# A change to a kernel

A Trainium2 kernel in raw Bass. Each change is traced through the code before it is run; then its result is given, and at the end why.

## The inputs

From the reference program:

~~~python
kernel_name = 'mk_lm_tower_d1_tok_ids1024_r4_026ec1'
~~~

The reference program's inputs, by name, type and shape:

~~~text
x: int32 [2, 1024]
L0_tok_domain_map: int32 [50257]
L0_tok_emb_table: float32 [50257, 256]
L0_tok_W_exp: float32 [8, 32, 256]
L0_tok_W_proj: float32 [8, 256, 32]
L0_attn_Wqkv_w: float32 [768, 256]
L0_attn_Wqkv_b: float32 [768]
L0_attn_out_w: float32 [256, 256]
L0_attn_out_b: float32 [256]
L0_attn_W_static: float32 [16, 16, 16]
L0_attn_Lambda_raw: float32 [16, 16, 16]
L0_attn_Gamma: float32 [16, 16, 16]
L0_ffn_weight: float32 [256, 256]
L0_ffn_bias: float32 [256]
~~~

## The kernel

This version passes the check below. Parts that the changes do not touch are left out, as marked.

~~~python
from contextlib import ExitStack
import numpy as np
import concourse.bass as bass
from concourse import mybir
from concourse.alu_op_type import AluOpType as ALU
F32 = mybir.dt.float32
BF16 = mybir.dt.bfloat16
I32 = mybir.dt.int32
ACT = mybir.ActivationFunctionType
AX = mybir.AxisListType
P = 128
BATCH, SEQ, DIM, HEADS, HD = 2, 1024, 256, 16, 16
TOKENS = BATCH * SEQ
NTILE = TOKENS // P
T = 512
TT = T // P
NC = TOKENS // T
KD = DIM // P
HG = HEADS * HD // P
UNITS = HG * HD
NB = 4
NA = HD // NB
PARTS = 3
NDOM, EXP = 8, 32
ROUND = 12582912.0
QMAX, QEPS, LNEPS = 127.0, 1e-8, 1e-5
LAG = 8
LEAD = 4
NVR, NVG, NU, NZ = 2, 4, 4, 8
FRONT, BACK, OWN = 1, -1, 0
PE_PLAN = [(0, OWN, "q", 1), (5, BACK, "attn", 0), (5.5, BACK, "attn", 1), (7, FRONT, "base_t", 0),
# ... lines 32 to 53 stand in the diff
        for tau, kind, name, half in plan:
            c = phase + kind
            if 0 <= c < NC:
                when = tau + phase * UNITS + lead
                at.setdefault(int(when // 1), []).append((when, name, c, half))
    for tau, name, half in setup:
# ... lines 60 to 72 stand in the diff
        hg, m = divmod(n, HD)
        return c, n, hg, m % NA, m // NA
    with ExitStack() as ctx:
        def sb(name, shape, dt=F32):
            return ctx.enter_context(nc.sbuf_tensor(name, shape, dt))
        def ps(name, shape, dt=F32):
            return ctx.enter_context(nc.psum_tensor(name, shape, dt))
        def sem(name):
            return ctx.enter_context(nc.semaphore(name))
        ids_sb = sb("ids_sb", [P, NTILE], I32)
        wexp = sb("wexp", [P, KD, NDOM * EXP])
        wproj = sb("wproj", [P, KD, DIM])
        wq = sb("wq", [P, KD, DIM])
        wk = sb("wk", [P, KD, DIM])
        wv = sb("wv", [P, KD, DIM])
        wo = sb("wo", [P, HG, DIM])
        wf = sb("wf", [P, KD, DIM])
        wf_parts = sb("wf_parts", [P, PARTS, KD, DIM], BF16)
        bq = sb("bq", [P, HG])
        bk = sb("bk", [P, HG])
        bk4 = sb("bk4", [P, HG])
# ... lines 94 to 106 stand in the diff
        rnd = sb("rnd", [P, 1])
        rnd_neg = sb("rnd_neg", [P, 1])
        dom_i = sb("dom_i", [P, NTILE], I32)
        dom_f = sb("dom_f", [P, NTILE])
        tok = sb("tok", [P, NTILE, DIM])
        emb_t = sb("emb_t", [P, KD, T])
        act_t = sb("act_t", [P, KD, T])
        masked = sb("masked", [P, TT, DIM])
        tmp_f = sb("tmp_f", [P, TT, DIM])
        tmp_b = sb("tmp_b", [P, TT, DIM])
# ... lines 117 to 123 stand in the diff
        vg = sb("vg", [P, NVG, T])
        uu = sb("uu", [P, NU, T])
        state = sb("state", [P, UNITS, T])
        zz = sb("zz", [P, NZ, T])
        bn = sb("bn", [P, 2, TT, 6])
        mv = sb("mv", [P, 2, TT, 2])
        ve = sb("ve", [P, 2, TT])
        sd = sb("sd", [P, 2, TT])
        nr = sb("nr", [P, 2, 4, TT])
        rstd = sb("rstd", [P, 2, TT])
        nmr = sb("nmr", [P, 2, TT])
        am = sb("am", [P, TT])
        xs = sb("xs", [P, TT])
        xinv = sb("xinv", [P, TT])
        wam = sb("wam", [P, KD])
        ws = sb("ws", [P, KD])
        winv = sb("winv", [P, KD])
        vr_ps = ps("vr_ps", [P, NVR, T])
        q_ps = ps("q_ps", [P, HG, T])
        y_ps = ps("y_ps", [P, T])
        scr = ps("scr", [P, 2, T])
        r_ps = ps("r_ps", [P, T])
        scr_two = [scr[:, i, :].rearrange("p (b d) -> p b d", b=2) for i in range(2)]
        scr_bf = [scr[:, i, 0:T // 2].bitcast(BF16).rearrange("p (k t) -> p k t", k=KD) for i in range(2)]
        s_ids = sem("s_ids")
        s_w_tok, s_w_tok2, s_w_qkv, s_w_unit, s_w_back = (sem(n) for n in ("s_w_tok", "s_w_tok2", "s_w_qkv", "s_w_unit", "s_w_back"))
        s_base = [sem(f"s_base{c}") for c in range(NC)]
        s_dom = [sem(f"s_dom{c}") for c in range(NC)]
        s_const = sem("s_const")
        s_cast = sem("s_cast")
        s_sig = sem("s_sig")
        s_ret = sem("s_ret")
        s_full = [sem("s_full0"), sem("s_full1")]
        s_free = [sem("s_free0"), sem("s_free1")]
        s_var = [sem("s_var1"), sem("s_var2")]
# ... lines 159 to 169 stand in the diff
        s_stored = sem("s_stored")
        s_vr = sem("s_vr")
        s_vg = sem("s_vg")
        s_u = sem("s_u")
        s_scan = sem("s_scan")
# ... lines 175 to 180 stand in the diff
            bank, before = use[name, c, h]
            eng.wait_ge(s_full[bank], before + 1)
            return bank
        def taken(eng, name, c, h):
            bank, before = use[name, c, h]
            eng.wait_ge(s_free[bank], before + 1)
        block = ctx.enter_context(nc.Block())
        @block.sync
        def _(sp):
            sp.dma_start(ids_sb[:], ids).then_inc(s_ids, 16)
            for dst, src in ((idf, ident), (wexp, w_exp), (domcol, dom_of_col)):
                sp.dma_start(dst[:], src).then_inc(s_w_tok, 16)
            sp.dma_start(wproj[:], w_proj).then_inc(s_w_tok2, 16)
            for dst, src in ((wv, w_v), (bv, b_v), (wk, w_k), (bk, b_k), (wq, w_q), (bq, b_q)):
# ... lines 195 to 211 stand in the diff
                    sp.dma_start(out_v[2 * c + h], tok[:, TT * c + 2 * h:TT * c + 2 * h + 2, :]).then_inc(s_stored, 16)
            move_v(0)
            for c in range(1, NC):
                if c >= 2:
                    store(c - 2)
                move_v(c)
            store(NC - 2)
            store(NC - 1)
            sp.wait_ge(s_stored, 16 * 2 * NC)
        @block.gpsimd
        def _(pool):
            pool.wait_ge(s_ids, 16)
            def gather(c, t):
                ix = bass.IndirectOffsetOnAxis(ap=ids_sb[:, TT * c + t:TT * c + t + 1], axis=0)
                pool.indirect_dma_start(tok[:, TT * c + t, :], None, table, ix).then_inc(s_base[c], 16)
            def domain(c, t):
# ... lines 228 to 241 stand in the diff
                    pool.wait_ge(s_w_back, 80)
# ... lines 243 to 249 stand in the diff
                    if n == 0:
                        taken(pool, "k", c, 0)
                        taken(pool, "k", c, 1)
                    pool.wait_ge(s_vg, slot + 1)
                    if slot >= NU:
                        pool.wait_ge(s_scan, slot - NU + 1)
                    pool.tensor_tensor(uu[:, slot % NU, :], vg[:, slot % NVG, :], kk[:, c % 2, hg, :],
                                       ALU.mult).then_inc(s_u, 1)
                for name, c, h in pool_at.get(slot, []):
                    stage[name](c, h)
        @block.scalar
        def _(act):
            act.wait_ge(s_w_tok, 48)
# ... lines 263 to 269 stand in the diff
            act.activation(bk4[:], bk[:], ACT.Copy, scale=0.25).then_inc(s_cast, 1)
            act.wait_ge(s_cast, 4)
            def evacuate(name, dst, reader):
                def step(c, h):
                    bank = filled(act, name, c, h)
                    if c >= 1 and reader:
                        filled(act, reader[0], c - 1, h if reader[1] is None else reader[1])
# ... lines 277 to 303 stand in the diff
                    act.wait_ge(s_u, UNITS * (c - 1))
                act.activation(kk[:, c % 2, hg, :], scr[:, bank, :], ACT.Identity, bias=bk4[:, hg:hg + 1],
                               scale=HD ** -0.5).then_inc(s_free[bank], 1)
            def y(c, hg):
                act.wait_ge(s_y, (UNITS * c + HD * (hg + 1)) // NA)
                if c >= 1:
                    filled(act, "attn", c - 1, 1)
                act.activation(y_t[:, hg, :], y_ps[:], ACT.Copy).then_inc(s_yt, 1)
            def sqrt(n):
                def step(c, _):
                    act.wait_ge(s_var[n], c + 1)
                    act.activation(sd[:, n, :], ve[:, n, :], ACT.Sqrt).then_inc(s_sqrt[n], 1)
                return step
            def xhat(n, dst):
                def step(c, _):
                    if n == 0 and c >= 1:
                        filled(act, "xhat_t", c - 1, 1)
                    act.wait_ge(s_rstd[n], c + 1)
                    for t in range(TT):
                        last = act.activation(dst[:, t, :], tok[:, TT * c + t, :], ACT.Identity,
                                              bias=nmr[:, n, t:t + 1], scale=rstd[:, n, t:t + 1])
                    last.then_inc(s_xhat[n], 1)
                return step
            def quant(c, _):
                act.wait_ge(s_amax, c + 1)
                for t in range(TT):
                    last = act.activation(tmp_b[:, t, :], tmp_b[:, t, :], ACT.Identity, bias=rnd[:],
                                          scale=xinv[:, t:t + 1])
                last.then_inc(s_cast, 1)
                act.wait_ge(s_cast, 5 + c)
                if c >= 1:
                    filled(act, "xq_t", c - 1, 1)
                act.activation(xq[:], tmp_b[:], ACT.Identity, bias=rnd_neg[:]).then_inc(s_xq, 1)
            def xq_evac(c, h):
                bank = filled(act, "xq_t", c, h)
                if c >= 1:
# ... lines 340 to 345 stand in the diff
                    last = act.activation(wf[:, k_, :], wf[:, k_, :], ACT.Identity, bias=rnd[:],
                                          scale=winv[:, k_:k_ + 1])
                last.then_inc(s_wq, 1)
            def w_hi(*_):
                for k_ in range(KD):
                    bank = filled(act, "w_t", 0, k_)
                    last = act.activation(wf_parts[:, 0, k_, :], scr[:, bank, 0:DIM], ACT.Copy)
                last.then_inc(s_wq, 1)
            def w_mid(*_):
                taken(act, "w_t", 0, 0)
                taken(act, "w_t", 0, 1)
# ... lines 357 to 365 stand in the diff
                    if slot >= NVG:
                        act.wait_ge(s_u, slot - NVG + 1)
                    n = slot % UNITS
                    act.activation(vg[:, slot % NVG, :], vr_ps[:, slot % NVR, :], ACT.Copy,
                                   scale=gam_sb[:, n:n + 1]).then_inc(s_vg, 1)
                for name, c, h in act_at.get(slot, []):
                    stage[name](c, h)
        @block.vector
        def _(dve):
            chain = [0]
            def link(ins):
                chain[0] += 1
# ... lines 378 to 380 left out
            dve.memset(rnd_neg[:], -ROUND).then_inc(s_const, 1)
            dve.wait_ge(s_sig, 1)
            dve.tensor_scalar(r_ps[:, 0:UNITS], lam_sb[:], -1.0, 1.0, ALU.mult, ALU.add).then_inc(s_ret, 1)
            def mask(c, h):
                if h == 0:
                    dve.wait_ge(s_dom[c], 16 * TT)
                    link(dve.tensor_copy(dom_f[:, TT * c:TT * c + TT], dom_i[:, TT * c:TT * c + TT]))
                bank = filled(dve, "expand", c, h)
                if c >= 1:
                    filled(dve, "masked_t", c - 1, h)
                for i in range(2):
                    t = 2 * h + i
# ... lines 393 to 403 stand in the diff
                    if h == 0:
                        return
                    link(last)
                    for t in range(TT):
                        last = dve.bn_aggr(mv[:, n, t, :], bn[:, n, t, :])
                    link(last)
                    dve.tensor_scalar(ve[:, n, :], mv[:, n, :, 1], LNEPS, None, ALU.add).then_inc(s_var[n], 1)
                return step
            def rsqrt(n):
                def step(c, _):
                    dve.wait_ge(s_sqrt[n], c + 1)
                    r0, sq, vs, fix = (nr[:, n, i, :] for i in range(4))
                    link(dve.reciprocal(r0, sd[:, n, :]))
                    link(dve.tensor_tensor(sq, r0, r0, ALU.mult))
                    link(dve.tensor_tensor(vs, sq, ve[:, n, :], ALU.mult))
                    link(dve.tensor_scalar(fix, vs, -0.5, 1.5, ALU.mult, ALU.add))
                    link(dve.tensor_tensor(rstd[:, n, :], r0, fix, ALU.mult))
                    dve.scalar_tensor_tensor(nmr[:, n, :], mv[:, n, :, 0], -1.0, rstd[:, n, :], ALU.mult,
                                             ALU.mult).then_inc(s_rstd[n], 1)
                return step
            def amax(c, _):
                dve.wait_ge(s_xhat[1], c + 1)
                link(dve.tensor_reduce(am[:], tmp_b[:], AX.X, ALU.max, apply_absolute_value=True))
                link(dve.tensor_scalar(xs[:], am[:], QEPS, 1.0 / QMAX, ALU.max, ALU.mult))
                dve.reciprocal(xinv[:], xs[:]).then_inc(s_amax, 1)
            def finish(c, h):
                bank = filled(dve, "ffn", c, h)
                if h == 0:
                    dve.wait_ge(s_h2b, c + 1)
                for i in range(2):
                    t = 2 * h + i
# ... lines 435 to 440 stand in the diff
                link(dve.tensor_scalar(ws[:], wam[:], QEPS, 1.0 / QMAX, ALU.max, ALU.mult))
                dve.reciprocal(winv[:], ws[:]).then_inc(s_wq, 1)
            def w_deq(*_):
                dve.wait_ge(s_wq, 2)
                for k_ in range(KD):
                    last = dve.tensor_scalar(wf[:, k_, :], wf[:, k_, :], -ROUND, ws[:, k_:k_ + 1], ALU.add, ALU.mult)
                last.then_inc(s_wq, 1)
            def w_res(*_):
                dve.wait_ge(s_wq, 4)
                for k_ in range(KD):
                    bank = filled(dve, "w_t", 0, k_)
                    dve.tensor_tensor(wf[:, k_, :], scr[:, bank, 0:DIM], wf_parts[:, 0, k_, :], ALU.subtract)\
                       .then_inc(s_free[bank], 1)
            def w_lo(*_):
                dve.wait_ge(s_wq, 5)
                dve.tensor_tensor(wf_parts[:, 2], wf[:], wf_parts[:, 1], ALU.subtract).then_inc(s_wq, 1)
            def scan(g):
                c, n, hg, a, b = unit(g)
                dve.wait_ge(s_u, g + 1)
                start = 0.0 if c % (SEQ // T) == 0 else state[:, n, T - 1:T]
                dve.tensor_tensor_scan(state[:, n, :], r_ps[:, n:n + 1].to_broadcast([P, T]), uu[:, g % NU, :],
                                       start, ALU.mult, ALU.add).then_inc(s_scan, 1)
            def product(g):
# ... lines 464 to 476 stand in the diff
                if 0 <= slot < NC * UNITS:
# ... lines 478 to 485 stand in the diff
        def _(pe):
            def scratch(name, c, h):
                bank, before = use[name, c, h]
                if before:
                    pe.wait_ge(s_free[bank], before)
                return bank
            def transposes(name, src, wait, ident_, view):
                def step(c, h):
                    bank = scratch(name, c, h)
                    wait(c, h)
                    for i in range(2):
                        for k_ in range(KD):
                            last = pe.transpose(view[bank][:, k_, P * i:P * i + P],
                                                src(c, 2 * h + i)[:, P * k_:P * k_ + P], ident_[:])
                    last.then_inc(s_full[bank], 1)
                return step
            def token_major(name, weight):
                def step(c, h):
                    bank = scratch(name, c, h)
                    if (name, c, h) == ("corr", 0, 0):
                        pe.wait_ge(s_cast, 3)
                    for i in range(2):
# ... lines 508 to 514 stand in the diff
                def step(c, hg):
                    bank = scratch(name, c, hg)
                    if c == 0:
                        pe.wait_ge(s_w_qkv, 96)
                    for k_ in range(KD):
                        last = pe.matmul(scr[:, bank, :], weight[:, k_, P * hg:P * hg + P], act_t[:, k_, :],
# ... lines 521 to 536 stand in the diff
                bank = scratch("ffn", c, h)
                if c == 0:
                    pe.wait_ge(s_wq, 6)
                taken(pe, "xq_t", c, h)
                for i in range(2):
                    t = 2 * h + i
                    for n in range(PARTS * KD):
                        p, k_ = n // KD, n % KD
                        last = pe.matmul(scr_two[bank][:, i, :], xq_t[:, k_, P * t:P * t + P], wf_parts[:, p, k_, :],
                                         start=(n == 0), stop=(n == PARTS * KD - 1))
                last.then_inc(s_full[bank], 1)
            def w_t(_, k_):
                bank = scratch("w_t", 0, k_)
                pe.wait_ge(s_wq, 3)
                for o in range(KD):
                    last = pe.transpose(scr[:, bank, P * o:P * o + P], wf[:, o, P * k_:P * k_ + P], idf[:])
                last.then_inc(s_full[bank], 1)
            stage = {"base_t": transposes("base_t", lambda c, t: tok[:, TT * c + t, :],
                                          lambda c, h: pe.wait_ge(s_base[c], 16 * TT), idf, scr_two),
                     "expand": token_major("expand", wexp),
                     "masked_t": transposes("masked_t", lambda c, t: masked[:, t, :],
                                            lambda c, h: taken(pe, "expand", c, h), idf, scr_two),
# ... lines 559 to 565 stand in the diff
            operand = {"expand": "base_t", "corr": "masked_t", "v": "xhat_t", "k": "xhat_t", "q": "xhat_t"}
# ... lines 567 to 573 stand in the diff
                  .then_inc(s_vr, 1)
            def collect(g):
# ... lines 576 to 585 stand in the diff
                if slot == 0:
                    pe.wait_ge(s_cast, 4)
                if 0 <= slot < NC * UNITS:
                    spread(slot)
                g = slot - LAG - NA + 1
                if g >= 0 and g % NA == 0 and g < NC * UNITS:
                    collect(g)
                for name, c, h in pe_at.get(slot, []):
                    if name in ("v", "k", "q"):
                        taken(pe, operand[name], c, 0)
                        taken(pe, operand[name], c, 1)
                    elif name in operand:
                        taken(pe, operand[name], c, h)
                    stage[name](c, h)
def kernel(**inputs):
    import concourse.bacc as _bacc
    from concourse.bass_utils import run_bass_kernel_spmd as _run
    def halves(m):
        return m.reshape(KD, P, -1).transpose(1, 0, 2)
    g = {k: np.asarray(v) for k, v in inputs.items()}
    rows = np.arange(DIM).reshape(HG, P // HD, NA, NB).transpose(0, 2, 1, 3).reshape(-1)
    w_qkv, b_qkv = g["L0_attn_Wqkv_w"], g["L0_attn_Wqkv_b"]
    def per_unit(m):
        m = m.reshape(HG, P // HD, NA, NB, HD).transpose(1, 4, 0, 3, 2)
        return m.reshape(P, UNITS)
    h8 = np.arange(P) // HD
    sel_v = np.zeros((PARTS, P // HD, NB, NB, P), np.float32)
    sel_y = np.zeros((P, NB, P // HD, NB), np.float32)
    for b in range(NB):
# ... lines 615 to 622 stand in the diff
        "table": g["L0_tok_emb_table"],
        "w_exp": halves(g["L0_tok_W_exp"].reshape(NDOM * EXP, DIM).T),
        "w_proj": halves(g["L0_tok_W_proj"].transpose(0, 2, 1).reshape(NDOM * EXP, DIM)),
        "w_q": halves(w_qkv[:DIM].T),
        "w_k": halves(w_qkv[DIM:2 * DIM].T),
        "w_v": halves(w_qkv[2 * DIM:][rows].T),
        "b_q": b_qkv[:DIM].reshape(HG, P).T,
        "b_k": b_qkv[DIM:2 * DIM].reshape(HG, P).T,
# ... lines 631 to 644 stand in the diff
    nc = _bacc.Bacc("TRN2", target_bir_lowering=False, num_devices=1)
    args = {}
    for name, a in arrays.items():
        arrays[name] = a = np.ascontiguousarray(a)
        args[name] = nc.dram_tensor(f"in_{name}", a.shape, mybir.dt.from_np(a.dtype), kind="ExternalInput").ap()
    out = nc.dram_tensor("out_h", (BATCH, SEQ, DIM), F32, kind="ExternalOutput").ap()
    tower_kernel(nc, out=out, **args)
    r = _run(nc, [{f"in_{name}": a for name, a in arrays.items()}], core_ids=[0])
    return r.results[0]["out_h"]
~~~

## The check

Each version is built for the chip and then run in the instruction-level simulator with its race detector on. The run must end, and the outputs must be finite and agree with the reference within bounds. A version can fail by a data race, a semaphore race, a deadlock, NaN or inf, wrong values, a read of memory that it has not written, or a refusal by the build. The simulator fills memory that was never written with NaN and refuses most reads of bytes that still belong to an earlier tile.

## Change 1, to the kernel above

~~~diff
--- before.py
+++ after.py
@@ -32,22 +32,22 @@
            (7.5, FRONT, "base_t", 1), (8.5, FRONT, "expand", 0), (9.2, FRONT, "expand", 1), (10, BACK, "xq_t", 0),
            (10.5, BACK, "xq_t", 1), (12, BACK, "ffn", 0), (12.5, BACK, "ffn", 1), (13, FRONT, "masked_t", 0),
            (13.5, FRONT, "masked_t", 1), (14.5, FRONT, "corr", 0), (15.2, FRONT, "corr", 1), (18, FRONT, "xhat_t", 0),
-           (18.5, FRONT, "xhat_t", 1), (19.5, FRONT, "v", 0), (20.5, FRONT, "v", 1), (21.5, FRONT, "k", 0),
-           (22.5, FRONT, "k", 1), (23.5, FRONT, "q", 0)]
-ACT_PLAN = [(1, OWN, "q", 1), (4, BACK, "y", 1), (6.4, BACK, "sqrt2", 0), (7.3, BACK, "xhat2", 0),
+           (18.5, FRONT, "xhat_t", 1), (19.5, FRONT, "v", 0), (20.1, FRONT, "v", 1), (21, FRONT, "v_less", 0), (21.2, FRONT, "v_less", 1), (22, FRONT, "v_less2", 0),
+           (22.2, FRONT, "v_less2", 1), (22.5, FRONT, "k", 0), (23.5, FRONT, "k", 1), (24.5, FRONT, "q", 0)]
+ACT_PLAN = [(1, OWN, "q", 1), (4, BACK, "y", 1), (5.5, BACK, "attn", 0), (6, BACK, "attn", 1), (6.4, BACK, "sqrt2", 0), (7.3, BACK, "xhat2", 0),
             (7.5, FRONT, "base_t", 0), (8, FRONT, "base_t", 1), (9, BACK, "quant", 0), (10.5, BACK, "xq_t", 0),
             (11, BACK, "xq_t", 1), (13.8, FRONT, "masked_t", 0), (14.2, FRONT, "masked_t", 1),
-            (16.4, FRONT, "sqrt1", 0), (17.3, FRONT, "xhat", 0), (18.5, FRONT, "xhat_t", 0),
-            (19, FRONT, "xhat_t", 1), (20, OWN, "y", 0), (20.4, FRONT, "v", 0), (21, FRONT, "v", 1),
-            (21.5, FRONT, "v_hi", 0), (22.2, FRONT, "k", 0), (23.4, FRONT, "k", 1), (23.6, FRONT, "v_mid", 0),
-            (24.5, FRONT, "q", 0)]
-DVE_PLAN = [(6, BACK, "attn", 0), (6.3, BACK, "attn", 1), (7, BACK, "rstd2", 0), (8, BACK, "amax", 0),
+            (15, FRONT, "corr", 0), (15.6, FRONT, "corr", 1), (16.4, FRONT, "sqrt1", 0), (17.3, FRONT, "xhat", 0), (18.5, FRONT, "xhat_t", 0),
+            (19, FRONT, "xhat_t", 1), (20, OWN, "y", 0), (20.4, FRONT, "v_hi", 0), (21, FRONT, "v_hi", 1),
+            (21.5, FRONT, "v_mid", 0), (22, FRONT, "v_mid", 1), (22.5, FRONT, "v_lo", 0), (23, FRONT, "v_lo", 1), (23.2, FRONT, "k", 0), (24.4, FRONT, "k", 1),
+            (25.5, FRONT, "q", 0)]
+DVE_PLAN = [(6, BACK, "stat2", 0), (6.3, BACK, "stat2", 1), (7, BACK, "rstd2", 0), (8, BACK, "amax", 0),
             (9.3, FRONT, "mask", 0), (9.8, FRONT, "mask", 1), (13, BACK, "out", 0), (13.4, BACK, "out", 1),
-            (15.2, FRONT, "corr", 0), (16, FRONT, "corr", 1), (17, FRONT, "rstd1", 0)]
-POOL_PLAN = [(-30, FRONT, "gather", 0), (-29, FRONT, "gather", 1), (-28, FRONT, "gather", 2), (-27, FRONT, "gather", 3), (-25, FRONT, "domain", 0), (-24, FRONT, "domain", 1), (-23, FRONT, "domain", 2), (-22, FRONT, "domain", 3), (9, BACK, "bias", 0), (22, FRONT, "v_res", 0), (24, FRONT, "v_lo", 0)]
+            (15.2, FRONT, "stat1", 0), (16, FRONT, "stat1", 1), (17, FRONT, "rstd1", 0)]
+POOL_PLAN = [(-30, FRONT, "gather", 0), (-29, FRONT, "gather", 1), (-28, FRONT, "gather", 2), (-27, FRONT, "gather", 3), (-25, FRONT, "domain", 0), (-24, FRONT, "domain", 1), (-23, FRONT, "domain", 2), (-22, FRONT, "domain", 3), (9, BACK, "bias", 0)]
 PE_SETUP = [(5, "w_t", 0), (5.5, "w_t", 1)]
-ACT_SETUP = [(4, "w_round", 0), (6, "w_hi", 0), (9, "w_mid", 0)]
-DVE_SETUP = [(3, "w_amax", 0), (5, "w_deq", 0), (7, "w_res", 0), (10, "w_lo", 0)]
+ACT_SETUP = [(10, "bo_hi", 0), (12, "bo_mid", 0), (14, "bo_lo", 0), (4, "w_round", 0), (6, "w_hi", 0), (9, "w_mid", 0)]
+DVE_SETUP = [(11, "bo_less", 0), (13, "bo_less2", 0), (3, "w_amax", 0), (5, "w_deq", 0), (7, "w_res", 0), (10, "w_lo", 0)]
 def calendar(plan, setup, lead):
     at = {}
     for phase in range(-1, NC + 1):
@@ -60,13 +60,13 @@
         at.setdefault(int(tau + lead), []).append((tau + lead, name, 0, half))
     return {slot: [entry[1:] for entry in sorted(todo)] for slot, todo in at.items()}
 def tower_kernel(nc, ids, domain_map, table, w_exp, w_proj, w_q, w_k, w_v, b_q, b_k, b_v, w_o, b_o,
-                 static, lam, gam, w_f, b_f, dom_of_col, ident, first_row, sel_v, sel_y, out):
+                 static, lam, gam, w_f, b_f, dom_of_col, ident, first_rows, sel_v, sel_y, out):
     pe_at = calendar(PE_PLAN, PE_SETUP, LEAD)
     act_at = calendar(ACT_PLAN, ACT_SETUP, LEAD)
     dve_at = calendar(DVE_PLAN, DVE_SETUP, 0)
     pool_at = calendar(POOL_PLAN, [], 0)
     SLOTS = range(-3 * UNITS, (NC + 1) * UNITS)
-    uses = [key for slot in SLOTS for key in pe_at.get(slot, [])]
+    uses = [key for slot in SLOTS for key in pe_at.get(slot, []) if not key[0].startswith("v_less")]
     use = {key: (n % 2, n // 2) for n, key in enumerate(uses)}
     def unit(g):
         c, n = divmod(g, UNITS)
@@ -94,13 +94,17 @@
         bv = sb("bv", [P, HG])
         bo = sb("bo", [P, DIM])
         bf = sb("bf", [P, DIM])
-        wst = sb("wst", [P, UNITS])
+        wst = sb("wst", [P, HG, P])
         lam_sb = sb("lam_sb", [P, UNITS])
         gam_sb = sb("gam_sb", [P, UNITS])
         domcol = sb("domcol", [P, NDOM * EXP])
         idf = sb("idf", [P, P])
         idb = sb("idb", [P, P], BF16)
-        row0 = sb("row0", [P, P])
+        rows32 = sb("rows32", [PARTS * 32, P])
+        rows = sb("rows", [PARTS * 32, P], BF16)
+        bo_part = sb("bo_part", [P, PARTS - 1, DIM], BF16)
+        bo_rows = sb("bo_rows", [PARTS * 32, DIM], BF16)
+        neg_idb = sb("neg_idb", [P, P], BF16)
         selv32 = sb("selv32", [PARTS * 32, NB, P])
         selv = sb("selv", [PARTS * 32, NB, P], BF16)
         sely = sb("sely", [P, NB, 32])
@@ -117,7 +121,7 @@
         xq = sb("xq", [P, TT, DIM], BF16)
         xq_t = sb("xq_t", [P, KD, T], BF16)
         kk = sb("kk", [P, 2, HG, T])
-        vv = sb("vv", [P, HG, T])
+        q_sb = sb("q_sb", [P, HG, T])
         v_part = [sb(f"v_part{p}", [P, HG, T], BF16) for p in range(PARTS)]
         v_rows = sb("v_rows", [PARTS * 32, 2, HG, NA, T], BF16)
         y_t = sb("y_t", [P, HG, T])
@@ -159,11 +163,11 @@
         s_sqrt = [sem("s_sqrt1"), sem("s_sqrt2")]
         s_rstd = [sem("s_rstd1"), sem("s_rstd2")]
         s_xhat = [sem("s_xhat1"), sem("s_xhat2")]
-        s_vhi = sem("s_vhi")
-        s_vres = sem("s_vres")
-        s_vmid = sem("s_vmid")
-        s_vlo = sem("s_vlo")
-        s_vrows = sem("s_vrows")
+        s_v = sem("s_v")
+        s_vleft_hi = sem("s_vleft_hi")
+        s_vleft = sem("s_vleft")
+        s_vpart = [sem("s_vhi"), sem("s_vmid")]
+        s_vrows = [sem(f"s_vrows{p}") for p in range(PARTS)]
         s_amax = sem("s_amax")
         s_xq = sem("s_xq")
         s_h2b = sem("s_h2b")
@@ -175,6 +179,7 @@
         s_z = sem("s_z")
         s_y = sem("s_y")
         s_yt = sem("s_yt")
+        s_bo = sem("s_bo")
         s_wq = sem("s_wq")
         s_dve = sem("s_dve")
         def filled(eng, name, c, h):
@@ -195,17 +200,21 @@
                 sp.dma_start(dst[:], src).then_inc(s_w_qkv, 16)
             for dst, src in ((lam_sb, lam), (gam_sb, gam), (wst, static), (selv32, sel_v), (sely, sel_y)):
                 sp.dma_start(dst[:], src).then_inc(s_w_unit, 16)
-            for dst, src in ((wf, w_f), (wo, w_o), (bo, b_o), (row0, first_row), (bf, b_f)):
+            for dst, src in ((wf, w_f), (wo, w_o), (bo, b_o), (rows32, first_rows), (bf, b_f)):
                 sp.dma_start(dst[:], src).then_inc(s_w_back, 16)
             out_v = out.rearrange("b (c t p) d -> (b c) p t d", c=2 * SEQ // T, p=P)
             def move_v(c):
                 if c >= 2:
                     sp.wait_ge(s_vr, UNITS * (c - 1))
-                for p, ready in enumerate((s_vhi, s_vmid, s_vlo)):
-                    sp.wait_ge(ready, c + 1)
+                for p in range(PARTS):
+                    if p < PARTS - 1:
+                        sp.wait_ge(s_vpart[p], HG * (c + 1))
+                    else:
+                        taken(sp, "v", c, 0)
+                        taken(sp, "v", c, 1)
                     for a in range(NA):
                         sp.dma_start(v_rows[32 * p:32 * p + 32, c % 2, :, a, :],
-                                     v_part[p][32 * a:32 * a + 32, :, :]).then_inc(s_vrows, 16)
+                                     v_part[p][32 * a:32 * a + 32, :, :]).then_inc(s_vrows[p], 16)
             def store(c):
                 for h in range(2):
                     taken(sp, "ffn", c, h)
@@ -228,14 +237,6 @@
                 ix = bass.IndirectOffsetOnAxis(ap=ids_sb[:, TT * c + t:TT * c + t + 1], axis=0)
                 pool.indirect_dma_start(dom_i[:, TT * c + t:TT * c + t + 1], None, domain_map, ix)\
                     .then_inc(s_dom[c], 16)
-            def v_res(c, _):
-                pool.wait_ge(s_vhi, c + 1)
-                pool.tensor_tensor(vv[:], vv[:], v_part[0][:], ALU.subtract).then_inc(s_vres, 1)
-            def v_lo(c, _):
-                pool.wait_ge(s_vmid, c + 1)
-                if c >= 1:
-                    pool.wait_ge(s_vrows, 16 * PARTS * NA * c)
-                pool.tensor_tensor(v_part[2][:], vv[:], v_part[1][:], ALU.subtract).then_inc(s_vlo, 1)
             def bias(c, _):
                 pool.wait_ge(s_xhat[1], c + 1)
                 if c == 0:
@@ -243,7 +244,7 @@
                 h = tok[:, TT * c:TT * c + TT, :]
                 pool.tensor_tensor(h, h, bf[:].rearrange("p (o d) -> p o d", o=1).to_broadcast([P, TT, DIM]),
                                    ALU.add).then_inc(s_h2b, 1)
-            stage = {"gather": gather, "domain": domain, "v_res": v_res, "v_lo": v_lo, "bias": bias}
+            stage = {"gather": gather, "domain": domain, "bias": bias}
             for slot in SLOTS:
                 if 0 <= slot < NC * UNITS:
                     c, n, hg, a, b = unit(slot)
@@ -263,7 +264,8 @@
             act.activation(idb[:], idf[:], ACT.Copy).then_inc(s_cast, 1)
             act.wait_ge(s_w_unit, 80)
             act.activation(lam_sb[:], lam_sb[:], ACT.Sigmoid).then_inc(s_sig, 1)
-            act.activation(selv[:], selv32[:], ACT.Copy).then_inc(s_cast, 1)
+            act.activation(selv[:], selv32[:], ACT.Copy)
+            act.activation(neg_idb[:], idf[:], ACT.Copy, scale=-1.0).then_inc(s_cast, 1)
             act.wait_ge(s_w_tok2, 16)
             act.activation(wproj[:], wproj[:], ACT.Copy, scale=0.1).then_inc(s_cast, 1)
             act.wait_ge(s_w_qkv, 96)
@@ -277,27 +279,28 @@
                     act.activation(dst[:, :, T // 2 * h:T // 2 * (h + 1)], scr_two[bank], ACT.Copy)\
                        .then_inc(s_free[bank], 1)
                 return step
+            def residual(name):
+                def step(c, h):
+                    bank = filled(act, name, c, h)
+                    act.activation(tok[:, TT * c + 2 * h:TT * c + 2 * h + 2, :], scr_two[bank], ACT.Copy)\
+                       .then_inc(s_free[bank], 1)
+                return step
             def q(c, hg):
                 bank = filled(act, "q", c, hg)
                 if c >= 1:
-                    act.wait_ge(s_z, UNITS * (c - 1) + HD * (hg + 1))
+                    act.wait_ge(s_y, (UNITS * (c - 1) + HD * (hg + 1)) // NA)
+                act.activation(q_sb[:, hg, :], scr[:, bank, :], ACT.Identity, bias=bq[:, hg:hg + 1])
                 act.activation(q_ps[:, hg, :], scr[:, bank, :], ACT.Identity, bias=bq[:, hg:hg + 1])\
                    .then_inc(s_free[bank], 1)
-            def v(c, hg):
-                bank = filled(act, "v", c, hg)
-                if c >= 1 and hg == 0:
-                    act.wait_ge(s_vlo, c)
-                act.activation(vv[:, hg, :], scr[:, bank, :], ACT.Identity, bias=bv[:, hg:hg + 1])\
-                   .then_inc(s_free[bank], 1)
-            def v_hi(c, _):
-                taken(act, "v", c, 0)
-                taken(act, "v", c, 1)
-                if c >= 1:
-                    act.wait_ge(s_vrows, 16 * PARTS * NA * c)
-                act.activation(v_part[0][:], vv[:], ACT.Copy).then_inc(s_vhi, 1)
-            def v_mid(c, _):
-                act.wait_ge(s_vres, c + 1)
-                act.activation(v_part[1][:], vv[:], ACT.Copy).then_inc(s_vmid, 1)
+            def v_part_of(p):
+                def step(c, hg):
+                    bank, _ = use["v", c, hg]
+                    act.wait_ge((s_v, s_vleft_hi, s_vleft)[p], HG * c + hg + 1)
+                    if c >= 1 and hg == 0:
+                        act.wait_ge(s_vrows[p], 16 * NA * c)
+                    act.activation(v_part[p][:, hg, :], scr[:, bank, :], ACT.Identity, bias=bv[:, hg:hg + 1])\
+                       .then_inc(s_free[bank] if p == PARTS - 1 else s_vpart[p], 1)
+                return step
             def k(c, hg):
                 bank = filled(act, "k", c, hg)
                 if c >= 2:
@@ -340,6 +343,18 @@
                     filled(act, "ffn", c - 1, h)
                 act.activation(xq_t[:, :, T // 2 * h:T // 2 * (h + 1)], scr_bf[bank], ACT.Copy)\
                    .then_inc(s_free[bank], 1)
+            def bo_hi(*_):
+                act.wait_ge(s_w_back, 80)
+                act.activation(rows[:], rows32[:], ACT.Copy)
+                act.activation(bo_part[:, 0, :], bo[:], ACT.Copy).then_inc(s_bo, 1)
+            def bo_mid(*_):
+                act.wait_ge(s_bo, 2)
+                act.activation(bo_rows[0:32, :], bo_part[0:32, 0, :], ACT.Copy)
+                act.activation(bo_rows[32:64, :], bo[32:64, :], ACT.Copy)
+                act.activation(bo_part[:, 1, :], bo[:], ACT.Copy).then_inc(s_bo, 1)
+            def bo_lo(*_):
+                act.wait_ge(s_bo, 4)
+                act.activation(bo_rows[64:96, :], bo[64:96, :], ACT.Copy).then_inc(s_bo, 1)
             def w_round(*_):
                 act.wait_ge(s_wq, 1)
                 for k_ in range(KD):
@@ -357,9 +372,10 @@
                 act.activation(wf_parts[:, 1], wf[:], ACT.Copy).then_inc(s_wq, 1)
             stage = {"base_t": evacuate("base_t", emb_t, ("corr", None)), "masked_t": evacuate("masked_t", emb_t, None),
                      "xhat_t": evacuate("xhat_t", act_t, ("q", 1)),
-                     "q": q, "v": v, "v_hi": v_hi, "v_mid": v_mid, "k": k, "y": y, "sqrt1": sqrt(0),
+                     "corr": residual("corr"), "attn": residual("attn"),
+                     "q": q, "v_hi": v_part_of(0), "v_mid": v_part_of(1), "v_lo": v_part_of(2), "k": k, "y": y, "sqrt1": sqrt(0),
                      "sqrt2": sqrt(1), "xhat": xhat(0, tmp_f), "xhat2": xhat(1, tmp_b), "quant": quant,
-                     "xq_t": xq_evac, "w_round": w_round, "w_hi": w_hi, "w_mid": w_mid}
+                     "xq_t": xq_evac, "w_round": w_round, "bo_hi": bo_hi, "bo_mid": bo_mid, "bo_lo": bo_lo, "w_hi": w_hi, "w_mid": w_mid}
             for slot in SLOTS:
                 if 0 <= slot < NC * UNITS:
                     act.wait_ge(s_vr, slot + 1)
@@ -393,11 +409,8 @@
                     last = dve.scalar_tensor_tensor(masked[:, t, :], domcol[:], dom_f[:, TT * c + t:TT * c + t + 1],
                                                     scr_two[bank][:, i, :], ALU.is_equal, ALU.mult)
                 last.then_inc(s_free[bank], 1)
-            def residual(n, name):
+            def stats(n, name):
                 def step(c, h):
-                    bank = filled(dve, name, c, h)
-                    x = tok[:, TT * c + 2 * h:TT * c + 2 * h + 2, :]
-                    dve.tensor_tensor(x, x, scr_two[bank], ALU.add).then_inc(s_free[bank], 1)
                     taken(dve, name, c, h)
                     for t in (2 * h, 2 * h + 1):
                         last = dve.bn_stats(bn[:, n, t, :], tok[:, TT * c + t, :])
@@ -435,6 +448,12 @@
                     x = tok[:, TT * c + t, :]
                     last = dve.scalar_tensor_tensor(x, scr_two[bank][:, i, :], xs[:, t:t + 1], x, ALU.mult, ALU.add)
                 last.then_inc(s_free[bank], 1)
+            def bo_less(*_):
+                dve.wait_ge(s_bo, 1)
+                dve.tensor_tensor(bo[:], bo[:], bo_part[:, 0, :], ALU.subtract).then_inc(s_bo, 1)
+            def bo_less2(*_):
+                dve.wait_ge(s_bo, 3)
+                dve.tensor_tensor(bo[:], bo[:], bo_part[:, 1, :], ALU.subtract).then_inc(s_bo, 1)
             def w_amax(*_):
                 dve.wait_ge(s_w_back, 80)
                 link(dve.tensor_reduce(wam[:], wf[:], AX.X, ALU.max, apply_absolute_value=True))
@@ -464,13 +483,13 @@
                 c, n, hg, a, b = unit(g)
                 if n % HD == 0:
                     taken(dve, "q", c, hg)
-                dve.wait_ge(s_scan, g + 1)
+                dve.wait_ge(s_scan, g + 2)
                 if g >= NZ:
-                    dve.wait_ge(s_y, (g - NZ) // NA + 1)
-                dve.scalar_tensor_tensor(zz[:, g % NZ, :], state[:, n, :], wst[:, n:n + 1], q_ps[:, hg, :], ALU.add,
-                                         ALU.mult).then_inc(s_z, 1)
-            stage = {"mask": mask, "corr": residual(0, "corr"), "rstd1": rsqrt(0), "attn": residual(1, "attn"),
-                     "rstd2": rsqrt(1), "amax": amax, "out": finish, "w_amax": w_amax, "w_deq": w_deq,
+                    dve.wait_ge(s_y, (g + 1 - NZ) // NA + 1)
+                q = q_ps[:, hg, :].rearrange("p (o t) -> p o t", o=1).to_broadcast([P, 2, T])
+                dve.tensor_tensor(zz[:, g % NZ:g % NZ + 2, :], state[:, n:n + 2, :], q, ALU.mult).then_inc(s_z, 1)
+            stage = {"mask": mask, "stat1": stats(0, "corr"), "rstd1": rsqrt(0), "stat2": stats(1, "attn"),
+                     "rstd2": rsqrt(1), "amax": amax, "out": finish, "w_amax": w_amax, "bo_less": bo_less, "bo_less2": bo_less2, "w_deq": w_deq,
                      "w_res": w_res, "w_lo": w_lo}
             dve.wait_ge(s_w_tok, 48)
             for slot in SLOTS:
@@ -478,8 +497,8 @@
                     if slot == 0:
                         dve.wait_ge(s_ret, 1)
                     scan(slot)
-                if 0 < slot <= NC * UNITS:
-                    product(slot - 1)
+                if 2 < slot <= NC * UNITS + 1 and slot % 2:
+                    product(slot - 3)
                 for name, c, h in dve_at.get(slot, []):
                     stage[name](c, h)
         @block.tensor
@@ -508,7 +527,9 @@
                         t = 2 * h + i
                         for k_ in range(KD):
                             last = pe.matmul(scr_two[bank][:, i, :], emb_t[:, k_, P * t:P * t + P], weight[:, k_, :],
-                                             start=(k_ == 0), stop=(k_ == KD - 1))
+                                             start=(k_ == 0), stop=(k_ == KD - 1 and name == "expand"))
+                        if name == "corr":
+                            last = pe.matmul(scr_two[bank][:, i, :], idf[:], tok[:, TT * c + t, :], start=False, stop=True)
                     last.then_inc(s_full[bank], 1)
                 return step
             def channel_major(name, weight):
@@ -521,16 +542,34 @@
                                          start=(k_ == 0), stop=(k_ == KD - 1))
                     last.then_inc(s_full[bank], 1)
                 return step
+            def v(c, hg):
+                bank = scratch("v", c, hg)
+                if c == 0:
+                    pe.wait_ge(s_w_qkv, 96)
+                for k_ in range(KD):
+                    last = pe.matmul(scr[:, bank, :], wv[:, k_, P * hg:P * hg + P], act_t[:, k_, :],
+                                     start=(k_ == 0), stop=(k_ == KD - 1))
+                last.then_inc(s_v, 1)
+            def v_less(p, left):
+                def step(c, hg):
+                    bank, _ = use["v", c, hg]
+                    pe.wait_ge(s_vpart[p], HG * c + hg + 1)
+                    pe.matmul(scr[:, bank, :], neg_idb[:], v_part[p][:, hg, :], start=False, stop=True,
+                              skip_group_check=True).then_inc(left, 1)
+                return step
             def attn(c, h):
                 bank = scratch("attn", c, h)
                 pe.wait_ge(s_yt, HG * (c + 1))
                 if c == 0:
                     pe.wait_ge(s_w_back, 80)
+                    pe.wait_ge(s_bo, 5)
                 for i in range(2):
                     t = 2 * h + i
-                    pe.matmul(scr_two[bank][:, i, :], row0[:], bo[:], start=True, stop=False)
+                    x = scr_two[bank][:, i, :]
+                    pe.matmul(x, rows[:], bo_rows[:], start=True, stop=False)
+                    pe.matmul(x, idf[:], tok[:, TT * c + t, :], start=False, stop=False)
                     for hg in range(HG):
-                        last = pe.matmul(scr_two[bank][:, i, :], y_t[:, hg, P * t:P * t + P], wo[:, hg, :],
+                        last = pe.matmul(x, y_t[:, hg, P * t:P * t + P], wo[:, hg, :],
                                          start=False, stop=(hg == HG - 1))
                 last.then_inc(s_full[bank], 1)
             def ffn(c, h):
@@ -559,7 +598,7 @@
                      "corr": token_major("corr", wproj),
                      "xhat_t": transposes("xhat_t", lambda c, t: tmp_f[:, t, :],
                                           lambda c, h: pe.wait_ge(s_xhat[0], c + 1), idf, scr_two),
-                     "v": channel_major("v", wv), "k": channel_major("k", wk), "q": channel_major("q", wq),
+                     "v": v, "v_less": v_less(0, s_vleft_hi), "v_less2": v_less(1, s_vleft), "k": channel_major("k", wk), "q": channel_major("q", wq),
                      "xq_t": transposes("xq_t", lambda c, t: xq[:, t, :], lambda c, h: pe.wait_ge(s_xq, c + 1),
                                         idb, scr_bf),
                      "attn": attn, "ffn": ffn, "w_t": w_t}
@@ -567,7 +606,8 @@
             def spread(g):
                 c, n, hg, a, b = unit(g)
                 if n == 0:
-                    pe.wait_ge(s_vrows, 16 * PARTS * NA * (c + 1))
+                    for p in range(PARTS):
+                        pe.wait_ge(s_vrows[p], 16 * NA * (c + 1))
                 if g >= NVR:
                     pe.wait_ge(s_vg, g - NVR + 1)
                 pe.matmul(vr_ps[:, g % NVR, :], selv[:, b, :], v_rows[:, c % 2, hg, a, :], start=True, stop=True)\
@@ -576,10 +616,13 @@
                 c, n, hg, a, b = unit(g)
                 if n % HD == 0 and g > 0:
                     pe.wait_ge(s_yt, g // HD)
-                pe.wait_ge(s_z, g + NA)
+                if b == 0:
+                    taken(pe, "q", c, hg)
+                    pe.matmul(y_ps[:], wst[:, hg, :], q_sb[:, hg, :], start=True, stop=False)
+                pe.wait_ge(s_z, (g + NA) // 2)
                 for a in range(NA):
                     last = pe.matmul(y_ps[32 * a:32 * a + 32, :], sely[:, b, :], zz[:, (g + a) % NZ, :],
-                                     start=(b == 0), stop=(b == NB - 1))
+                                     start=False, stop=(b == NB - 1), skip_group_check=True)
                 last.then_inc(s_y, 1)
             pe.wait_ge(s_w_tok, 48)
             for slot in SLOTS:
@@ -615,8 +658,13 @@
         for h in range(P // HD):
             sel_v[:, h, b, b, h8 == h] = 1.0
             sel_y[h8 == h, b, h, b] = 1.0
-    first_row = np.zeros((P, P), np.float32)
-    first_row[0] = 1.0
+    first_rows = np.zeros((PARTS * 32, P), np.float32)
+    first_rows[::32] = 1.0
+    static = np.zeros((P // HD, HD, HG, NA, P // HD, NB), np.float32)
+    w = g["L0_attn_W_static"].reshape(HG, P // HD, NA, NB, HD)
+    for h in range(P // HD):
+        static[h, :, :, :, h, :] = w[:, h].transpose(3, 0, 1, 2)
+    static = static.reshape(P, HG, P)
     arrays = {
         "ids": g["x"].reshape(NTILE, P).T,
         "domain_map": g["L0_tok_domain_map"].reshape(-1, 1),
@@ -631,14 +679,14 @@
         "b_v": b_qkv[2 * DIM:][rows].reshape(HG, P).T,
         "w_o": halves(g["L0_attn_out_w"].T[rows]),
         "b_o": np.broadcast_to(g["L0_attn_out_b"], (P, DIM)),
-        "static": per_unit(g["L0_attn_W_static"]),
+        "static": static,
         "lam": per_unit(g["L0_attn_Lambda_raw"]),
         "gam": per_unit(g["L0_attn_Gamma"]),
         "w_f": halves(g["L0_ffn_weight"]),
         "b_f": np.broadcast_to(g["L0_ffn_bias"], (P, DIM)),
         "dom_of_col": np.broadcast_to(np.arange(NDOM * EXP, dtype=np.float32) // EXP, (P, NDOM * EXP)),
         "ident": np.eye(P, dtype=np.float32),
-        "first_row": first_row,
+        "first_rows": first_rows,
         "sel_v": sel_v.reshape(PARTS * 32, NB, P),
         "sel_y": sel_y.reshape(P, NB, 32),
     }
~~~

### Trace

1. The hunks in order:
- Plans: `v_less`, `v_less2`, `v_lo`, ACT `corr`/`attn`, DVE `stat1`/`stat2` and the `bo_*` setup are new. Pool `v_res`/`v_lo` go.
- `uses` skips keys that start with `v_less`, so it sets the scr banks and counts.
- Buffers: `wst` becomes [P,HG,P]; `rows32`, `rows`, `bo_part`, `bo_rows`, `neg_idb` and `q_sb` are added; `vv` goes.
- Semaphores: `s_v`, `s_vleft_hi`, `s_vleft`, `s_vpart`, a list `s_vrows`, and `s_bo`.
- SP: `move_v` waits per part.
- ACT: `neg_idb`, `residual`, `q` writing twice, `v_part_of`, `bo_*`.
- DVE: `stats`, `bo_less*`, paired `product`.
- PE: identity matmul in `corr` and `attn`, own `v`, `v_less`, `y_ps` seeded by `wst`, new waits in `spread` and `collect`.
- Host: `first_rows`, `static`.

2. Bias parts. ACT `bo_hi` gives `s_bo` 1, DVE `bo_less` 2, `bo_mid` 3, `bo_less2` 4, `bo_lo` 5, and `attn` waits for 5. `bo_rows` is written over 0:32, 32:64 and 64:96, and `rows` over all 96, so the K=96 matmul reads no unwritten bytes. Is there a cycle, with DVE waiting in slot 11 on ACT slot 14? ACT slot 14 needs `s_u` 11, so pool needs `s_scan` 7, and DVE has issued 12 scans. `s_bo` makes no cycle.

3. Paired product. DVE slot 3 runs `product(0)`, slot 5 `product(2)`, slot 129 `product(126)`, which waits `s_scan` 128. `s_z` counts pairs: `collect(0)` waits (0+4)//2 = 2, both pairs of its block. `product(8)` waits `s_y` (9-8)//4+1 = 1, and `product(12)` waits 2, so the `zz` slots are released before reuse. One operand is SBUF and one is PSUM, which is legal on VectorE.

4. `y_ps`. The `wst` matmul has `start=True` over 128 partitions, and the 32-partition matmuls add with `start=False`. The Trainium skill's PSUM page says a matmul without the first flag adds where the bit is set, and the full-width write set every column in all four quadrants. The column order of `static` is (NA, h, NB), that is 32a+4h+b, the order of `sely`. `pe.wait_ge(s_yt, g // HD)` precedes the overwrite.

5. `q` on ACT now waits `s_y` instead of `s_z`. For q(c,1) at ACT slot 32c+5 the wait is 8c, met by `collect` at PE slot 32c+7. `spread(32c+7)` needs `s_vg` 32c+6, and ACT has already issued `vg` for slot 32c+5, giving exactly 32c+6. This is tight, but the wait `pe.wait_ge(s_vg, g - NVR + 1)` is met.

6. The v split. ACT reads `scr[bank]` after `s_v`, PE subtracts after `s_vpart[0]`, ACT reads after `s_vleft_hi`, PE subtracts after `s_vpart[1]`, ACT reads after `s_vleft` and then increments `s_free[bank]`. Values: bias is added at each read, so mid = v+b-hi, as wanted. The accesses to the bank alternate under waits.

7. Counters of the scr banks. `use = {key: (n % 2, n // 2) ...}` still counts each `v` key, since `"v"` does not start with `v_less`. `s_free[bank]` gets its one increment per `v` from `v_lo`. Does `s_full[bank]` get one? The old `v` was `channel_major("v", wv)`, ending in `last.then_inc(s_full[bank], 1)`. The new `v` ends in `last.then_inc(s_v, 1)`. The two subtractions end in `.then_inc(left, 1)` with `left` = `s_vleft_hi` or `s_vleft`. None increments `s_full`.

8. Count phase -1, where only FRONT entries exist, all for c=0. The keys are base_t 0,1 (n=0,1), expand (2,3), masked_t (4,5), corr (6,7), xhat_t (8,9), v (10,11), k (12,13), q 0 (14). `w_t` comes at slot 9, later than all of them. So v 0 is (bank 0, before 5), k 0 is (bank 0, before 6), q 0 is (bank 0, before 7).

9. ACT `k(0,0)` opens with `filled(act, "k", c, hg)`, and the printed body is `eng.wait_ge(s_full[bank], before + 1)`: `s_full[0]` >= 7. The increments on bank 0 by then are base_t 0, expand 0, masked_t 0, corr 0, xhat_t 0 and k 0, which makes 6. The seventh was v's and is gone.

10. Can a later PE instruction bring the seventh? k 1 goes to bank 1: `s_full[1]` also reaches only 6 against 7. Next PE runs q 0 on bank 0: `scratch` does `pe.wait_ge(s_free[0], 7)`. `s_free[0]` has base_t, expand, masked_t, corr, xhat_t and v (from `v_lo`), six in all; the seventh comes from ACT's `k(0,0)`, which is the instruction that is waiting. PE waits on ACT and ACT waits on PE.

11. Are earlier waits met? expand, masked_t, corr and xhat_t precede v in both banks, so their counts are unshifted. For v 0, `s_free[0]` >= 5 holds. `v_hi`, `v_mid` and `v_lo` use their own semaphores; at c=0 they do not wait on `s_vrows`. k 0's `scratch` wants `s_free[0]` >= 6, met by `v_lo`. So the run gets as far as `k(0,0)` and stops there.

12. Remaining places. ACT residual: `taken(dve, name, c, h)` orders `bn_stats` after the write of `tok`. In `corr` the identity matmul reads `tok` before ACT overwrites it under `filled`. In `move_v`, four DMAs add 64 per part per chunk, matching `16 * NA * c`. No fault there comes before the one in step 10.

13. Weighing: the missing `s_full` increment is certain on every schedule, in the prologue before unit 0. It leaves ACT waiting for `s_full[0]` 7 at value 6 and PE waiting for `s_free[0]` 7 at value 6. No race or bad value was found before that point. The forecast is a deadlock.

Verdict before the run: it deadlocks (chance of passing: 3 in 100).

### Result

The version deadlocked.

~~~text
DeadlockException: Deadlock detected!
simulate(): machine quiescent with 17 timeline(s) still parked — deadlock:
  core 0 I-1440: parked on SemWait { wait: SyncWait { sync_type: semaphore, id: 144, ant_name: Some("s_u"), wait_mode: sem_ge_imm, wait_value: Some(1), wait_reg: None }, receive_overhead_ns: 7 }
  core 0 I-209: parked on SemWait { wait: SyncWait { sync_type: semaphore, id: 120, ant_name: Some("s_free0"), wait_mode: sem_ge_imm, wait_value: Some(7), wait_reg: None }, receive_overhead_ns: 8 }
  core 0 I-2272: parked on SemWait { wait: SyncWait { sync_type: semaphore, id: 120, ant_name: Some("s_free0"), wait_mode: sem_ge_imm, wait_value: Some(7), wait_reg: None }, receive_overhead_ns: 12 }
  core 0 I-701: parked on SemWait { wait: SyncWait { sync_type: semaphore, id: 118, ant_name: Some("s_full0"), wait_mode: sem_ge_imm, wait_value: Some(7), wait_reg: None }, receive_overhead_ns: 8 }
[cut]
~~~

## Why change 1 failed

Another version passed the same check. Against the failing version (the hunks that bear on the fault; 2 others are left out):

~~~diff
--- before.py
+++ after.py
@@ -163,9 +163,7 @@
         s_sqrt = [sem("s_sqrt1"), sem("s_sqrt2")]
         s_rstd = [sem("s_rstd1"), sem("s_rstd2")]
         s_xhat = [sem("s_xhat1"), sem("s_xhat2")]
-        s_v = sem("s_v")
-        s_vleft_hi = sem("s_vleft_hi")
-        s_vleft = sem("s_vleft")
+        s_vleft = [sem("s_vleft0"), sem("s_vleft1")]
         s_vpart = [sem("s_vhi"), sem("s_vmid")]
         s_vrows = [sem(f"s_vrows{p}") for p in range(PARTS)]
         s_amax = sem("s_amax")
@@ -294,8 +292,9 @@
                    .then_inc(s_free[bank], 1)
             def v_part_of(p):
                 def step(c, hg):
-                    bank, _ = use["v", c, hg]
-                    act.wait_ge((s_v, s_vleft_hi, s_vleft)[p], HG * c + hg + 1)
+                    bank = filled(act, "v", c, hg)
+                    if p:
+                        act.wait_ge(s_vleft[p - 1], HG * c + hg + 1)
                     if c >= 1 and hg == 0:
                         act.wait_ge(s_vrows[p], 16 * NA * c)
                     act.activation(v_part[p][:, hg, :], scr[:, bank, :], ACT.Identity, bias=bv[:, hg:hg + 1])\
@@ -549,13 +548,13 @@
                 for k_ in range(KD):
                     last = pe.matmul(scr[:, bank, :], wv[:, k_, P * hg:P * hg + P], act_t[:, k_, :],
                                      start=(k_ == 0), stop=(k_ == KD - 1))
-                last.then_inc(s_v, 1)
-            def v_less(p, left):
+                last.then_inc(s_full[bank], 1)
+            def v_less(p):
                 def step(c, hg):
                     bank, _ = use["v", c, hg]
                     pe.wait_ge(s_vpart[p], HG * c + hg + 1)
                     pe.matmul(scr[:, bank, :], neg_idb[:], v_part[p][:, hg, :], start=False, stop=True,
-                              skip_group_check=True).then_inc(left, 1)
+                              skip_group_check=True).then_inc(s_vleft[p], 1)
                 return step
             def attn(c, h):
                 bank = scratch("attn", c, h)
~~~

The scr banks are counted by `use = {key: (n % 2, n // 2) ...}`. Every key there must give one increment of `s_full[bank]` and one of `s_free[bank]`.

The new PE `v` keeps its keys but ends in `last.then_inc(s_v, 1)`. The v subtractions increment `s_vleft_hi` and `s_vleft`.

In chunk 0, k 0 is key 12: bank 0, before 6. ACT's `filled` therefore asks `s_full0` >= 7. base_t, expand, masked_t, corr, xhat_t and k give 6. This is I-701.

q 0 is key 14, before 7, so `scratch` asks `s_free0` >= 7. The seventh increment is the one ACT's parked `k` would make. Pool's `taken(pool, "k", c, 0)` also asks 7. These two are likely I-209 and I-2272; the message names no engine. DVE's first scan is likely the `s_u` wait.

The repair's `last.then_inc(s_full[bank], 1)` restores the seventh increment. Its `bank = filled(act, "v", c, hg)` takes over the wait once made on `s_v`. This cures the fault.

The deciding rule is the code's own counting. A chip would hang too, since the waits cannot be met; the Trainium skill's page on debugging hangs lists unsatisfiable semaphore waits as a cause (not run). The earlier kernel built `v` with `channel_major`, which increments `s_full[bank]`.

The trace in hindsight. The forecast was right. Step 7 decided it by finding that nothing increments `s_full` for `v`, and steps 8 to 10 turned that into numbers: 6 against 7 on `s_full[0]`, then 6 against 7 on `s_free[0]`. The message shows both wait values. Step 10 left out that Pool parks on the same `s_free0` value through `taken(pool, "k", c, 0)`; this changes nothing. The count rests on printed lines. No printed hunk of the repair touches the paired product or the split `s_vrows` counts; two hunks are not printed, so the passing run is only weak support for them, and it does not settle the chip.

To carry over. When a stage that shares rotating banks gets its own completion semaphore, check that it still makes the one full and one free increment its key is counted for, and recount the next user's wait on the same bank.
